# A change to a kernel

A Trainium2 kernel in Tile. Each change is traced through the code before it is run; then its result is given, and at the end why.

## The inputs

From the reference program:

~~~python
kernel_name = 'mk_adj_preln_d4_adj_64_060e91'
~~~

The reference program's inputs, by name, type and shape:

~~~text
x: float32 [4096, 64]
adj: float32 [4096, 4096]
L0_gnn_W: float32 [64, 64]
L0_gnn_b: float32 [64]
L0_gnn_scale: float32 []
L0_gnn_Wq: float32 [64, 64]
L0_gnn_bq: float32 [64]
L0_gnn_scale_q: float32 []
L0_gnn_Wk: float32 [64, 64]
L0_gnn_bk: float32 [64]
L0_gnn_scale_k: float32 []
L0_gnn_att_bias: float32 []
L0_gnn_att_scale: float32 []
L1_gnn_weight: float32 [64, 64]
L1_gnn_bias: float32 [64]
L2_gnn_t: float32 [1]
L3_gnn_W: float32 [64, 128]
~~~

## The kernel

This version passes the check below. Parts that the changes do not touch are left out, as marked.

~~~python
import random
from collections import deque
from contextlib import ExitStack
from types import SimpleNamespace
import concourse.bass as bass
import concourse.tile as tile
from concourse import mybir
from concourse.masks import make_identity
from concourse._compat import with_exitstack
F32 = mybir.dt.float32
BF16 = mybir.dt.bfloat16
FP8 = mybir.dt.float8e4
FP16 = mybir.dt.float16
# ... lines 14 to 18 left out
I32 = mybir.dt.int32
PSUM = bass.MemoryType.PSUM
N = 4096
D = 64
P = 128
NT = N // P
IB = 512
NIB = N // IB
CI = IB // P
CG = 2
NG = NT // CG
QUAD = P // NT
EPS = 1e-5
# ... lines 32 to 42 stand in the diff
    tc: tile.TileContext,
    x: bass.AP,
    adjt: bass.AP,
    vecs: bass.AP,
    wts: bass.AP,
    wnb: bass.AP,
    out: bass.AP,
):
    nc = tc.nc
    cpool = ctx.enter_context(tc.tile_pool(name="const", bufs=1))
    vec = cpool.tile([P, NV], F32, name="vec")
# ... lines 54 to 69 stand in the diff
    nc.vector.memset(eps, EPS)
    eps_up = cpool.tile([P, 1], F32, name="eps_up")
# ... lines 72 to 83 stand in the diff
    exp_s = cpool.tile([P, 3], F32, name="exp_s")
    nc.scalar.activation(exp_s, scal[:, 0:3], AF.Exp)
    tried = cpool.tile([P, 1], F32, name="tried")
    nc.scalar.activation(tried, exp_s[:, 0:1], AF.Sqrt)
    att_a = cpool.tile([P, 1], F32, name="att_a")
    att_c = cpool.tile([P, 1], F32, name="att_c")
# ... lines 90 to 93 left out
    level = cpool.tile([P, 2], F32, name="level")
    for n, unit in enumerate((UNIT, 1.0)):
# ... lines 96 to 102 stand in the diff
    def over_rows(v, r):
        return v.unsqueeze(1).to_broadcast([P, r, v.shape[-1]])
    def model(general):
        sfx = "_g" if general else ""
        stack = ExitStack()
        def pool(name, bufs, on=stack, **kw):
            return on.enter_context(tc.tile_pool(name=name + sfx, bufs=bufs, **kw))
        HR = 8
        ROWS = ((16, 16), (0, 16))
        main = pool("main", 1)
        x_sb = main.tile([P, NT, D], F32, name="x_sb" + sfx)
        rdegs = main.tile([P, NT], F32, name="rdegs" + sfx)
# ... lines 115 to 125 left out
        masks = {}
        def get_mask(mp, ib):
            masks[ib] = mp.tile([P, NT, IB], FP8, name=f"mask{ib}{sfx}")
        loaded = [0]
        def load_masks(n):
            while n and not general and loaded[0] < len(todo) and todo[loaded[0]][0] in masks:
                ib, g = todo[loaded[0]]
                nc.gpsimd.dma_start(out=masks[ib][:, g * CG : (g + 1) * CG, :], in_=adjt[ib, g])
                loaded[0] += 1
                n -= 1
        EARLY = 4
        CHECKED = 3
# ... lines 138 to 148 stand in the diff
        mp0 = pool("mask_a", 1, side="right")
        for ib in order0[:EARLY]:
            get_mask(mp0, ib)
        l0 = ExitStack()
        ck = None if general else pool("ck", 1, l0)
# ... lines 154 to 156 left out
        def rows_tile(name, tag, on=epi, bufs=1, dtype=F32):
            return on.tile([P, CI, D], dtype, tag=name, name=f"{name}{tag}{sfx}", bufs=bufs)
# ... lines 159 to 165 stand in the diff
            elif vector:
                nc.vector.tensor_scalar(asb, acc, scale, None, ALU.mult)
            elif isinstance(scale, float):
                nc.scalar.activation(asb, acc, AF.Copy, scale=scale)
# ... lines 170 to 187 stand in the diff
            if scale is None:
                nc.scalar.copy(v, pt)
            else:
                for c in range(CI):
                    nc.scalar.activation(
                        v[:, c, :], pt[:, c, :], AF.Copy, scale=scale[:, c : c + 1]
# ... lines 194 to 197 left out
        def split(h, s2, rows, steps=2):
            nc.gpsimd.tensor_scalar(s2[:, rows, 0, :], h, 1.0 / STEP, None, ALU.mult)
            for _ in range(steps):
                yield
            nc.vector.scalar_tensor_tensor(
                s2[:, rows, 1, :], s2[:, rows, 0, :], -STEP, h, ALU.mult, ALU.add
            )
        def rsqrt(v, tag, on=epi, n=CI, key=""):
            y, a = (small(f"rs_{a}{key}", tag, on, n) for a in "ya")
            nc.vector.tensor_scalar(
                y.bitcast(I32), v.bitcast(I32), -0.5, 1597463007.0, ALU.mult, ALU.add
            )
            for _ in range(3):
                nc.gpsimd.tensor_tensor(a, y, y, ALU.mult)
                nc.gpsimd.tensor_tensor(a, a, v, ALU.mult)
# ... lines 213 to 222 stand in the diff
                        sq[:, c, :], xr[:, c, :], AF.Copy, scale=-1.0 / D,
                        accum_out=st[:, c : c + 1],
                    )
            else:
# ... lines 227 to 233 stand in the diff
                for c in range(CI):
                    nc.scalar.activation(
                        sq[:, c, :], xc[:, c, :], AF.Square, accum_out=va[:, c : c + 1]
                    )
            else:
                nc.scalar.activation(sq, xc, AF.Square)
                yield
# ... lines 241 to 247 stand in the diff
                yield
                nc.vector.reciprocal(rs, rs)
            else:
                nc.vector.tensor_scalar(va, va, 1.0 / D / up / up, EPS / up / up, ALU.mult, ALU.add)
                rs = rsqrt(va, tag)
                yield
# ... lines 254 to 260 stand in the diff
        def push(job, lag):
            jobs.append([job, lag])
        def step():
            for job in list(jobs):
                if job[0] is not None and next(job[0], jobs) is jobs:
# ... lines 266 to 271 left out
        ready = {}
        def need(layer, t):
            while t // CI not in ready.setdefault(layer, set()):
                assert jobs
                step()
        def drain():
            while jobs:
                step()
        def block(ib):
            return slice(ib * CI, (ib + 1) * CI)
        def load(stream, ib, g, name):
            at = stream.tile([P, CG, IB], F32, tag="at", name=f"{name}_{ib}_{g}{sfx}")
# ... lines 284 to 298 stand in the diff
            k = checks.popleft()
# ... lines 300 to 328 stand in the diff
            more_in()
        brow = pro.tile([P, 3 * D], BF16, name="brow" + sfx)
        ones = pro.tile([P, P], BF16, name="ones" + sfx)
        nc.vector.memset(ones, 1.0)
        def bias_rows():
            v = vec[:, V_B : V_B + 3 * D]
            sel = pro.tile([P, 3], F32, name="sel" + sfx)
            high = pro.tile([P, 3 * D], BF16, name="high" + sfx)
            left, part = (
                pro.tile([P, 3 * D], F32, name=f"brow_{a}{sfx}") for a in ("left", "part")
# ... lines 339 to 341 left out
            for n in range(3):
                nc.gpsimd.tensor_copy(high, v if n == 0 else left)
                to = total if n == 0 else part
# ... lines 345 to 354 left out
            def add(self, engine, us, emit, *after, takes=(), frees=None, at=0.0, form=None):
                part = SimpleNamespace(
                    engine=engine, us=us, emit=emit, after=after, takes=takes, frees=frees, at=at,
                    form=form, n=len(self.parts), then=[], place=None,
                )
                for q in after:
                    q.then.append(part)
                self.parts.append(part)
                return part
# ... lines 364 to 430 left out
        def turn_tile(part, name, shape=(P, CI, P)):
            on, tag = (pm, "pr") if part.place == "pm" else (pa0, "pa")
            return on.tile(list(shape), F32, tag=tag, name=name + sfx)
        def before0(todo, gr, bias):
            v = SimpleNamespace()
            r0, R = ROWS[gr]
            HALF = range(R // HR)
            K, HK = R // 2, HR // 2
            lead = gr == 0
            def add(engine, us, emit, *after, **kw):
                return todo.add(engine, us, emit, *after, **kw)
# ... lines 442 to 515 left out
            def across(frm, name, needs, to, waits=()):
                done = []
                for u in HALF:
                    t = add("PE", 0.7, turned_half(frm, u, name), *needs[u], takes=TURN)
                    done.append(add("ACT", 0.6, laid(to, u, name), t, *waits, frees=t))
                return done
            ht = across(lambda u: v.xc[:, of(u), :], "h", [[x] for x in xn], "ht")
            def product(frm, pairs, n, first, start, name):
                w = n * D
                sets = K if n == 1 else HK
                def emit(_):
                    if start:
                        v.ps = ppro.tile([P, CG, IB], F32, tag="ps", name=f"ps_{name}{gr}{sfx}")
                        for s in range(2):
                            half = slice(s * D, (s + 1) * D)
                            nc.tensor.matmul(
                                v.ps[:, s, 0 : sets * w].rearrange("p (k d) -> p k d", d=w), ones[half, :],
                                brow[half, first : first + w].unsqueeze(1).to_broadcast([D, sets, w]),
                                start=True, stop=False, skip_group_check=True,
                            )
                    for k, pair in pairs:
                        for s in range(2):
                            half = slice(s * D, (s + 1) * D)
                            nc.tensor.matmul(
                                v.ps[:, s, k * w : (k + 1) * w], getattr(v, frm)[half, pair, :],
                                w_sb[half, first : first + w],
                                start=False, stop=True, skip_group_check=True,
                            )
                return emit
# ... lines 545 to 613 left out
            def factors(name, frm, buf, n, scales, frm_parts, waits):
# ... lines 615 to 628 left out
                for j in range(n * len(HALF)):
                    sq.append(
                        add("ACT", 0.57, squares(name, frm, buf, n, j), sg, *waits, *sq[-1:])
# ... lines 632 to 709 left out
        def count_constants():
# ... lines 711 to 726 left out
            own = float(MAX_NEIGH * 128)
# ... lines 728 to 737 left out
        def count_constants_2():
            own = float(MAX_NEIGH * 128)
            for q in range(QUAD):
                at = slice(q * NT, (q + 1) * NT)
                yield
                nc.scalar.activation(beyond[at, at], after[at, at], AF.Relu, scale=-1.0 / 128)
                for n in range(LANES):
# ... lines 745 to 760 stand in the diff
        spare, turn = [], [0]
        edge = [False]
        qts = {}
        def queries_turned(ib, pt):
# ... lines 765 to 769 left out
        def queries_laid(ib, pt):
            qt = work.tile([P, IB], F32, tag="qt", name=f"qt_{ib}{sfx}", bufs=2)
            to = qt.rearrange("p (k c i) -> p k c i", k=CI // 2, c=2)
# ... lines 773 to 778 left out
        def queries(ib):
# ... lines 780 to 783 left out
            pt = pm.tile([P, CI, P], F32, tag="pr", name=f"pq_{ib}{sfx}")
# ... lines 785 to 797 left out
            sq = rows_tile("sq", tag)
# ... lines 799 to 832 left out
        def sigmoids(ps, to=None):
# ... lines 834 to 932 left out
        with tc.manual_schedule():
# ... lines 934 to 951 left out
            for size in sizes:
# ... lines 953 to 971 left out
                for ib, g, att in late:
# ... lines 973 to 978 left out
                    if at == NG - 1:
                        push(rows0(ib, evacuated(ib, acc, 0)), 10)
                    done += 1
                late = now
            edge[0] = True
            if len(checks) % 2:
                check()
# ... lines 986 to 1000 stand in the diff
        def bank(b, name, shape=(P, IB)):
            return banks.tile(list(shape), F32, tag=f"bank{b}", name=name + sfx)
        COUNTS = (0, 1, 2, 5, 6)
        SUMS = (2, 5, 6, 0, 1)
        sums_begun = [0]
        def next_sum(layer, ib):
# ... lines 1007 to 1016 stand in the diff
            for _ in range(steps):
                yield
            pf = pm.tile([P, CI], F32, tag="pr", name="pf")
# ... lines 1020 to 1044 stand in the diff
                for q in range(QUAD):
                    nc.tensor.matmul(
                        pc[q * NT : (q + 1) * NT, :], lane[:, NT - 1 - t : 2 * NT - 1 - t],
                        masks[quad * QUAD + q][:, t, :],
                        start=(t == 0), stop=(t == NT - 1), skip_group_check=True,
# ... lines 1050 to 1052 left out
                if t % 8 == 0:
                    step()
# ... lines 1055 to 1061 stand in the diff
            pw = bank(COUNTS[0], "pw", (P, D))
            nc.tensor.matmul(
# ... lines 1064 to 1066 left out
            bound, steps, turn = (small(f"wn_{a}", "", work1, 1) for a in ("b", "s", "t"))
# ... lines 1068 to 1080 left out
        def degrees_of(quad):
            pd = pm.tile([P, CI, QUAD], F32, tag="pr", name=f"pd_{quad}")
# ... lines 1083 to 1089 left out
            to = rdegs[:, rows].rearrange("p (s c) -> p s c", s=QUAD)
# ... lines 1091 to 1093 left out
        def both(s2, t):
            return s2[:, t, :, :].rearrange("p k d -> p (k d)")
        GROUPS = ((0, 1), (2, 3), (4, 5), (6, 7))
        MOST = 120.0
        many, turns = {}, [0]
# ... lines 1099 to 1101 left out
        def numbered(quad):
            pn = bank(COUNTS[turns[0] % len(COUNTS)], f"pn_{quad}")
            turns[0] += 1
            nc.tensor.matmul(
                pn, beyond, many[quad], start=True, stop=False, skip_group_check=True
# ... lines 1107 to 1116 stand in the diff
                saturate=False,
            )
            for q in range(QUAD):
                rows = slice(q * NT, (q + 1) * NT)
                for n in range(LANES):
                    queue = nc.scalar if n and quad == 0 and q < 2 else nc.sync
# ... lines 1123 to 1126 left out
        def features_apart():
            for n in range(LANES):
                nc.sync.dma_start(
                    out=apart_s[n * NT : (n + 1) * NT, :],
                    in_=s2a[KEPT + n : KEPT + n + 1, :, :, :].rearrange("p t k d -> p t (k d)"),
                )
        def counted(units):
            cnts = []
            for ib, t in units:
                cnt = bank(COUNTS[turns[0] % len(COUNTS)], f"cnt_{ib}_{t}")
# ... lines 1137 to 1143 stand in the diff
                if t < 0:
                    lanes = slice(ib % QUAD * NT, (ib % QUAD + 1) * NT)
                    nc.tensor.matmul(
                        cnt, later[lanes, :], many[ib // QUAD][lanes, :],
                        start=False, stop=True, skip_group_check=True,
                    )
            return cnts
        def weights(units, cnts, k):
# ... lines 1152 to 1158 stand in the diff
                ws.append(w.bitcast(BF16))
            return ws
        with tc.manual_schedule():
            accs = {}
            def products(units, ws):
                for (ib, t), w in zip(units, ws):
# ... lines 1165 to 1171 left out
                    if t < 0:
                        push(rows1(ib, evacuated(ib, accs[ib], 1, level[:, 0:1], False, ib % 2)), 5)
                        if general:
                            drain()
            def giving(blocks):
                for ib in blocks:
                    yield
# ... lines 1179 to 1185 stand in the diff
            if general:
                all_taken(range(QUAD))
# ... lines 1188 to 1194 stand in the diff
                20: scaled, 28: scaled,
            })
            chunks_counted(1, {4: lambda: numbered(0), 16: wide, 24: wide})
            if general:
                drain()
# ... lines 1200 to 1203 left out
            late, k, moved = None, 0, False
            for blocks in GROUPS:
                units = [(ib, t) for t in reversed(range(-1, NT)) for ib in blocks]
                for at in range(0, len(units), CI):
                    now = units[at : at + CI]
                    cnts = counted(now)
                    ws = weights(now, cnts, k)
# ... lines 1211 to 1217 stand in the diff
                    if k == 4 and not general:
                        numbered(1)
                    if not moved and len(ready.get(1, ())) == NIB:
# ... lines 1221 to 1223 left out
                if not general:
                    push(giving(blocks), 2)
# ... lines 1226 to 1295 stand in the diff
            xr, h = x_sb[:, rows, :], fa[:, rows, :]
            nc.vector.scalar_tensor_tensor(xr, h, -0.1 / UP, xr, ALU.mult, ALU.add)
            asb = evacuated(ib, acc, 2, sums_level, third=ib % 3 == 2)
            yield
            yield
            pt = turned(asb, None, tag)
# ... lines 1302 to 1317 left out
            pt = bank(4, f"ph{tag}", (P, CI, P))
# ... lines 1319 to 1323 left out
            ht = epi2.tile([P, CI // 2, P], F32, tag="ht", name=f"ht{tag}{sfx}")
# ... lines 1325 to 1327 left out
            pn = [bank(3 + s, f"pn{tag}_{s}", (P, 2 * CI, D)) for s in range(2)]
            for c in range(CI):
                s, k = c % 2, c // 2
# ... lines 1331 to 1348 stand in the diff
            late = ib == NIB - 2
            asb = evacuated(ib, acc, 3, sums_level, third=ib % 3 == 2)
            yield
            if not late:
                yield
            pt = turned(asb, 3 + ib % 2, tag)
# ... lines 1355 to 1395 stand in the diff
                at = load(stream2, ib, g, "atd")
                for c in range(CI):
                    for d in range(CG):
                        nc.tensor.matmul(
                            pd[:, c : c + 1], at[:, d, c * P : (c + 1) * P], one,
                            start=(g == 0 and c == 0 and d == 0), stop=(g == NG - 1 and d == CG - 1),
                            skip_group_check=True,
                        )
            to = rdegs[:, block(ib)]
# ... lines 1405 to 1426 stand in the diff
        return any_odd
    any_odd = model(False)
    with tc.If(any_odd[0] > 0):
# ... lines 1430 to 1434 left out
):
# ... lines 1436 to 1445 left out
    wnb = np.zeros((D + 1, D + 1), w3.dtype)
    wnb[:D, :D] = w3[:, D:].T
    wnb[D, D] = 1
# ... lines 1449 to 1463 left out
    args = [
        nc.dram_tensor(k, v.shape, mybir.dt.from_np(v.dtype), kind="ExternalInput").ap()
        for k, v in arrays.items()
    ]
    args.append(nc.dram_tensor("out_dram", (P, NT, D), F32, kind="ExternalOutput").ap())
# ... lines 1469 to 1473 left out
~~~

## The check

Each version is built for the chip and then run in the instruction-level simulator with its race detector on. The run must end, and the outputs must be finite and agree with the reference within bounds. A version can fail by a data race, a semaphore race, a deadlock, NaN or inf, wrong values, a read of memory that it has not written, or a refusal by the build. The simulator fills memory that was never written with NaN and refuses most reads of bytes that still belong to an earlier tile. Tile gives a tile its slot at its first write; tiles of one tag take their slots in the order in which the code first writes them, while other ready work may be reordered; a deadlock over slots is found when the kernel is built.

## Change 1, to the kernel above

~~~diff
--- before.py
+++ after.py
@@ -32,11 +32,12 @@
 MAX_NEIGH = 100
 LANES = 2
 KEPT = P - LANES
+MOST_CHECKS = 176
 UP, STEP = 2.0**23, 2.0**11
 V_B, V_BQK, V_BIAS, V_SC = 0, D, 3 * D, 4 * D
 NV = 4 * D + 5
 W_L, W_QK, W_1, W_X = 0, D, 3 * D, 4 * D
-NW = 5 * D
+NW = 3 * D
 @with_exitstack
 def kernel_body(
     ctx: ExitStack,
@@ -54,16 +55,17 @@
     nc.scalar.dma_start(out=vec, in_=vecs.to_broadcast([P, NV]))
     scal = vec[:, V_SC : V_SC + 5]
     bias1 = vec[:, V_BIAS : V_BIAS + D]
-    w_sb = cpool.tile([P, NW], F32, name="w_sb")
-    wxn_sb = cpool.tile([P, 2, D], F32, name="wxn_sb")
-    def weights_in():
+    wln_sb = cpool.tile([P, 3, D], F32, name="wln_sb")
+    def weights_in(w_sb):
         for s in range(2):
-            nc.sync.dma_start(out=w_sb[s * D : (s + 1) * D, :], in_=wts)
+            nc.sync.dma_start(out=w_sb[s * D : (s + 1) * D, :], in_=wts[:, 0:NW])
     def more_in():
         for s in range(2):
             half = slice(s * D, (s + 1) * D)
-            nc.sync.dma_start(out=wxn_sb[half, 0, :], in_=wts[:, W_X : W_X + D])
-            nc.sync.dma_start(out=wxn_sb[half, 1, :], in_=wnb[0:D, 0:D])
+            nc.sync.dma_start(
+                out=wln_sb[half, 0:2, :].rearrange("p s d -> p (s d)"), in_=wts[:, W_1 : W_X + D]
+            )
+            nc.sync.dma_start(out=wln_sb[half, 2, :], in_=wnb[0:D, 0:D])
     one = cpool.tile([P, 1], F32, name="one")
     nc.vector.memset(one, 1.0)
     eps = cpool.tile([P, 1], F32, name="eps")
@@ -72,12 +74,10 @@
     nc.vector.memset(eps_up, EPS / UP / UP)
     ident = cpool.tile([P, P], F32, name="ident")
     make_identity(nc, ident)
-    fold = cpool.tile([P, D], F32, name="fold")
-    nc.vector.tensor_tensor(fold, ident[:, 0:D], ident[:, D:P], ALU.add)
     after = cpool.tile([P, P], BF16, name="after")
     beyond = cpool.tile([P, P], BF16, name="beyond")
-    pair = cpool.tile([P, NT], BF16, name="pair")
-    apart = cpool.tile([P, P], BF16, name="apart")
+    pair = cpool.tile([P, NIB // QUAD, NT], BF16, name="pair")
+    apart = cpool.tile([P, NIB // QUAD, P], BF16, name="apart")
     later = cpool.tile([P, P], BF16, name="later")
     lane = cpool.tile([P, 2 * NT - 1], BF16, name="lane")
     part = cpool.tile([P, QUAD], BF16, name="part")
@@ -96,7 +96,7 @@
         nc.vector.memset(level[0:D, n : n + 1], unit * STEP / UP)
         nc.vector.memset(level[D:P, n : n + 1], unit / UP)
     turn_v = cpool.tile([P, 1], F32, name="turn_v")
-    odd = cpool.tile([P, NIB * NT], F32, name="odd")
+    odd = cpool.tile([P, MOST_CHECKS], F32, name="odd")
     nc.gpsimd.memset(odd, 0.0)
     def bc(col, r):
         return col.unsqueeze(2).to_broadcast([P, r, D])
@@ -138,11 +138,8 @@
         ATTS = 2 if general else 6
         parts = pool("parts", 1)
         s2a = parts.tile([P, NT, 2, D], FP16, name="s2a" + sfx)
-        apart_m = {0: parts.tile([P, QUAD, IB], FP8, name="apart_m0" + sfx)}
-        if not general:
-            nc.gpsimd.memset(apart_m[0][LANES * NT : P, :, :].bitcast(I32), 0)
-        else:
-            nc.vector.memset(apart_m[0][LANES * NT : P, :, :].bitcast(I32), 0)
+        apart_m = parts.tile([P, QUAD, IB], FP8, name="apart_m" + sfx)
+        (nc.vector if general else nc.gpsimd).memset(apart_m.bitcast(I32), 0)
         q_sb = s2a.rearrange("p t k d -> p t (k d)").bitcast(F32)
         epi = pool("epi", 1)
         pm = pool("pm", 1, space=PSUM)
@@ -159,7 +156,7 @@
         def small(name, tag, on=epi, n=CI):
             return on.tile([P, n], F32, tag=name, name=f"{name}{tag}{sfx}")
         def evacuated(ib, acc, layer, scale=None, vector=False, third=False):
-            on, bufs = (epi, 1) if third or layer == 0 else (evac, 2)
+            on, bufs = (epi, 1) if third or layer == 0 else (evac, 2 if general else 1)
             asb = on.tile([P, IB], F32, tag="asb", name=f"asb{layer}_{ib}{sfx}", bufs=bufs)
             if scale is None:
                 nc.scalar.copy(asb, acc)
@@ -170,18 +167,15 @@
             else:
                 nc.scalar.activation(asb, acc, AF.Identity, scale=scale)
             return asb
-        def turned(asb, b, tag, adding=False):
-            shape = (P, CI, D if adding else P)
+        def turned(asb, b, tag):
+            shape = (P, CI, P)
             if b is None:
                 pt = pm.tile(list(shape), F32, tag="pr", name=f"pt{tag}{sfx}")
             else:
                 pt = bank(b, f"pt{tag}", shape)
             for c in range(CI):
                 part = asb[:, c * P : (c + 1) * P]
-                if adding:
-                    nc.tensor.matmul(pt[:, c, :], part, fold, start=True, stop=True)
-                else:
-                    nc.tensor.transpose(pt[:, c, :], part, ident)
+                nc.tensor.transpose(pt[:, c, :], part, ident)
             return pt
         def halves_added(to, asb, pt, scale=None):
             v = asb.rearrange("p (c i) -> p c i", c=CI)
@@ -213,10 +207,15 @@
                 nc.gpsimd.tensor_scalar(a, a, -0.5, 1.5, ALU.mult, ALU.add)
                 nc.gpsimd.tensor_tensor(y, y, a, ALU.mult)
             return y
-        def norm(rows, h, tag, table, up=UP, by_act=False):
-            xr = x_sb[:, rows, :]
+        def norm(rows, h, tag, table, up=UP, by_act=False, xr=None, kept=None, sq=None, pool=False):
             st, va = small("st", tag), small("va", tag)
-            sq = rows_tile("sq", tag)
+            xc = xr
+            if xr is None:
+                xr = x_sb[:, rows, :]
+            if kept is not None:
+                st = kept[0][:, rows]
+            if sq is None:
+                sq = rows_tile("sq", tag)
             if by_act:
                 for c in range(CI):
                     nc.scalar.activation(
@@ -227,7 +226,8 @@
                 nc.vector.tensor_reduce(st, xr, AX.X, ALU.add)
                 nc.vector.tensor_scalar(st, st, -1.0 / D, None, ALU.mult)
             yield
-            xc = rows_tile("xc", tag)
+            if xc is None:
+                xc = rows_tile("xc", tag)
             nc.gpsimd.tensor_tensor(xc, xr, bc(st, CI), ALU.add)
             yield
             if by_act:
@@ -241,7 +241,7 @@
                 nc.vector.tensor_reduce(va, sq, AX.X, ALU.add)
             if table:
                 yield
-                rs = small("rs", tag)
+                rs = small("rs", tag) if kept is None else kept[1][:, rows]
                 nc.scalar.activation(
                     rs, va, AF.Sqrt, bias=eps if up == 1.0 else eps_up, scale=1.0 / D / up / up
                 )
@@ -254,7 +254,13 @@
                 yield
                 yield
             h = xc if h is None else h
-            nc.vector.scalar_tensor_tensor(h, xc, 0.0, bc(rs, CI), ALU.max, ALU.mult)
+            if pool:
+                nc.gpsimd.tensor_scalar(h, xc, 0.0, None, ALU.max)
+                nc.gpsimd.tensor_tensor(h, h, bc(rs, CI), ALU.mult)
+            else:
+                nc.vector.scalar_tensor_tensor(h, xc, 0.0, bc(rs, CI), ALU.max, ALU.mult)
+            if kept is not None:
+                nc.gpsimd.tensor_tensor(st, st, rs, ALU.mult)
             yield
             return h
         jobs = deque()
@@ -284,15 +290,17 @@
             nc.sync.dma_start(out=at, in_=adjt[ib, g])
             return at
         checks = deque(() if general else range(NIB * NT))
-        more = []
+        WIDE = 3
+        more, loads, wide_pool = [None] * WIDE, [0], []
         def lane_of(ib, n):
             return masks[ib][KEPT + n : KEPT + n + 1, :, :]
         def apart_rows(ib, n):
-            return apart_m[ib // QUAD][n * NT : (n + 1) * NT, ib % QUAD, :]
+            at = (ib // QUAD * LANES + n) * NT
+            return apart_m[at : at + NT, ib % QUAD, :]
         def taken(ib):
             for n in range(LANES):
                 nc.sync.dma_start(out=apart_rows(ib, n), in_=lane_of(ib, n))
-        fetched = deque()
+        fetched, made = deque(), [0]
         def fetch(tiles):
             if not checks:
                 return
@@ -300,29 +308,33 @@
             ib, t = divmod(k, NT)
             if tiles == 2 and k % 2 == 0:
                 checks.popleft()
-                at = more[0].tile([P, CG, IB], F32, tag="ckw", name=f"ckw_{k}", bufs=more[1])
+                at = more[loads[0] % len(more)]
+                loads[0] += 1
+                if at is None:
+                    at = wide_pool[0].tile([P, CG, IB], F32, tag="ckw", name=f"ckw_{k}", bufs=WIDE)
                 nc.sync.dma_start(out=at, in_=adjt[ib, t // CG])
             else:
                 at = ck.tile([P, IB], F32, tag="ck", name=f"ck_{k}", bufs=CHECKED)
                 nc.sync.dma_start(out=at, in_=adjt[ib, t // CG][:, t % CG, :])
             fetched.append((k, at))
-        AHEAD = 3
+        ahead = [3]
         def check(tiles=1):
-            for _ in range(1 if tiles == 1 else AHEAD - len(fetched)):
+            for _ in range(1 if tiles == 1 else ahead[0] - len(fetched)):
                 fetch(tiles)
             if fetched:
                 k, at = fetched.popleft()
                 nc.vector.scalar_tensor_tensor(
-                    at, at, 0.0, at, ALU.not_equal, ALU.not_equal, accum_out=odd[:, k : k + 1]
-                )
+                    at, at, 0.0, at, ALU.not_equal, ALU.not_equal, accum_out=odd[:, made[0] : made[0] + 1]
+                )
+                made[0] += 1
         pro_stack = ExitStack()
         work = pool("work0", 1, l0)
         pro = pool("pro", 1, pro_stack, side="right")
         pa0 = pool("pa0", 1, l0, space=PSUM)
         pp = pool("pp0", 2, l0, space=PSUM)
         ppro = pool("pp_p", 1, pro_stack, space=PSUM)
-        if not general:
-            weights_in()
+        w_sb = pro.tile([P, NW], F32, name="w_sb" + sfx)
+        weights_in(w_sb)
         for gr in range(1, len(ROWS)):
             rows_in(gr)
         if not general:
@@ -745,16 +757,18 @@
                     to = slice(n * NT, (n + 1) * NT)
                     yield
                     nc.scalar.activation(later[at, to], beyond[at, at], AF.Copy, scale=-128.0)
-            for n in range(LANES):
-                at = slice(n * NT, (n + 1) * NT)
+            for m in range(NIB // QUAD * LANES):
+                n = m % LANES
+                at, to = (slice(a * NT, (a + 1) * NT) for a in (m, n))
                 eye = ident[at, at]
                 yield
-                nc.scalar.activation(pair[at, :], eye, AF.Copy)
-                yield
-                nc.scalar.activation(apart[at, at], eye, AF.Copy, scale=own)
+                quad = m // LANES
+                nc.scalar.activation(pair[at, quad, :], eye, AF.Copy)
+                yield
+                nc.scalar.activation(apart[at, quad, to], eye, AF.Copy, scale=own)
                 if n > 0:
                     yield
-                    nc.scalar.activation(apart[at, 0:NT], eye, AF.Copy, scale=-128.0)
+                    nc.scalar.activation(apart[at, quad, 0:NT], eye, AF.Copy, scale=-128.0)
             yield
             nc.gpsimd.memset(after[:, KEPT:P], 0.0)
         stream0 = pool("stream0", 1, l0) if general else None
@@ -986,15 +1000,17 @@
             if general:
                 drain()
         l0.close()
-        s2b = None
+        s2b = s23 = None
         parts_b = pool("parts_b", 1)
         fa = parts_b.tile([P, NT, D], F32, name="fa" + sfx)
+        kept = [parts_b.tile([P, NT], F32, name=f"kept{n}{sfx}") for n in range(2)]
         if not general:
-            s2b = parts_b.tile([P, NT, 2, D], FP16, name="s2b")
-            more[:] = pool("ck2", 1), 4
+            s23 = parts_b.tile([P, NT, 4, D], FP16, name="s23")
+            s2b = s23[:, :, 0:2, :]
+            wide_pool.append(pool("ck2", 1))
         evac = pool("evac", 1)
-        apart_m[1] = parts_b.tile([P, QUAD, IB], FP8, name="apart_m1" + sfx)
         apart_s = parts_b.tile([P, 2 * D], FP16, name="apart_s" + sfx)
+        temps = pool("temps", 1)
         l1 = ExitStack()
         work1 = pool("work1", 1, l1)
         banks = pool("banks", 1, space=PSUM)
@@ -1007,10 +1023,8 @@
             sums_begun[0] += 1
             return bank(SUMS[(sums_begun[0] - 1) % len(SUMS)], f"acc{layer}_{ib}")
         def flagged(flag):
-            steps = 7
+            steps = 7 if general else 4
             while checks or fetched:
-                check(2)
-                steps = max(steps - 1, 3)
                 yield
             bad = small("bad", "")[:, 0:1]
             nc.vector.tensor_reduce(bad, odd, AX.X, ALU.add)
@@ -1020,25 +1034,82 @@
             nc.tensor.matmul(pf[0:1, 0:1], bad, one, start=True, stop=True)
             yield
             nc.vector.tensor_scalar(flag, pf[0:1, 0:1], 1.0, None, ALU.min)
+        used, counting = set(), [True]
+        def claim(what):
+            while what in used:
+                yield
+            used.add(what)
+        def turn_of_banks():
+            if not counting[0]:
+                return 4
+            turns[0] += 1
+            return COUNTS[(turns[0] - 1) % len(COUNTS)]
         def rows1(ib, asb):
             tag = f"1_{ib}"
             rows = block(ib)
             xr = x_sb[:, rows, :]
             yield
+            yield from claim("bank")
             pt = pm.tile([P, CI, D], F32, tag="pr", name=f"pr{tag}{sfx}")
             for c in range(CI):
                 nc.tensor.matmul(
-                    pt[:, c, :], asb[:, c * P : (c + 1) * P], w_sb[:, W_1 : W_1 + D],
+                    pt[:, c, :], asb[:, c * P : (c + 1) * P], wln_sb[:, 0, :],
                     start=True, stop=True,
                 )
             yield
             nc.vector.tensor_tensor(xr, xr, pt, ALU.add)
             yield
+            used.discard("bank")
             h = fa[:, rows, :]
-            yield from norm(rows, h, tag, True)
-            if not general:
-                yield from split(h, s2b, rows)
-                ready.setdefault(2, set()).add(ib)
+            if general:
+                yield from norm(rows, h, tag, True)
+                return
+            early, late = ib < NIB - 4, ib >= NIB - 2
+            yield from norm(rows, h, tag, True, kept=kept, pool=early)
+            yield from split(h, s2b, rows)
+            yield
+            if early:
+                nc.gpsimd.tensor_scalar(h, h, -0.1 / UP, None, ALU.mult)
+                nc.gpsimd.tensor_tensor(h, h, xr, ALU.add)
+            else:
+                nc.vector.scalar_tensor_tensor(h, h, -0.1 / UP, xr, ALU.mult, ALU.add)
+            yield
+            scratch = s23[:, rows, 2:4, :].rearrange("p t k d -> p t (k d)").bitcast(F32)
+            yield from norm(rows, h, f"3_{ib}", True, 1.0, late, h, sq=scratch, pool=early)
+            for _ in range(6 if late else 1):
+                yield
+            yield from claim("rows")
+            yield from claim("bank")
+            pt = pm.tile([P, CI, P], F32, tag="pr", name=f"ph_{ib}")
+            for c in range(CI // 2):
+                nc.tensor.transpose(
+                    pt[:, c, :], h[:, 2 * c : 2 * c + 2, :].rearrange("p c d -> p (c d)"), ident
+                )
+            yield
+            ht = temps.tile([P, CI // 2, P], F32, tag="ht", name=f"ht_{ib}")
+            nc.scalar.copy(ht, pt[:, 0 : CI // 2, :])
+            for _ in range(2 if late else 1):
+                yield
+            pn = [
+                pm.tile([P, CI // 2, 2, D], F32, tag="pr", name=f"pn_{ib}_0"),
+                bank(turn_of_banks(), f"pn_{ib}_1", (P, CI // 2, 2, D)),
+            ]
+            v = temps.tile([P, CI, D], F32, tag="two", name=f"v2_{ib}")
+            for c in range(CI):
+                half = slice(c % 2 * D, (c % 2 + 1) * D)
+                nc.tensor.matmul(
+                    pn[c % 2][:, c // 2, :, :].rearrange("p s d -> p (s d)"),
+                    ht[half, c // 2, :],
+                    wln_sb[half, 1:3, :].rearrange("p s d -> p (s d)"), start=True, stop=True,
+                )
+            for n in (1, 0):
+                nc.scalar.copy(h[:, n::2, :], pn[n][:, :, 0, :])
+                nc.scalar.copy(v[:, n::2, :], pn[n][:, :, 1, :])
+            yield
+            used.discard("bank")
+            yield from split(v, s23[:, :, 2:4, :], rows)
+            used.discard("rows")
+            ready.setdefault(2, set()).add(ib)
         def chunks_counted(quad, meanwhile):
             pc = bank(3 + quad, f"many{quad}")
             for t in range(NT):
@@ -1055,7 +1126,7 @@
             many[quad] = work1.tile([P, IB], BF16, name=f"many{quad}{sfx}")
             nc.scalar.copy(many[quad], pc)
         def weights_scaled():
-            wn = wxn_sb[:, 1, :]
+            wn = wln_sb[:, 2, :]
             size = work1.tile([P, D], F32, name="wn_size")
             nc.vector.scalar_tensor_tensor(size, wn, -1.0, wn, ALU.mult, ALU.max)
             yield
@@ -1107,10 +1178,10 @@
             )
             for q in range(QUAD):
                 nc.tensor.matmul(
-                    pn[q * NT : (q + 1) * NT, :], pair, apart_m[quad][:, q, :],
+                    pn[q * NT : (q + 1) * NT, :], pair[:, quad, :], apart_m[:, q, :],
                     start=False, stop=q == QUAD - 1, skip_group_check=True,
                 )
-            two = work1.tile([P, LANES, IB], FP8, tag="two", name=f"two_{quad}{sfx}")
+            two = temps.tile([P, LANES, IB], FP8, tag="two", name=f"two_{quad}{sfx}")
             nc.vector.tensor_scalar(two[:, 0, :], pn, MOST, None, ALU.min, saturate=False)
             nc.vector.scalar_tensor_tensor(
                 two[:, 1, :], pn, MOST, two[:, 0, :], ALU.min, ALU.subtract,
@@ -1137,7 +1208,7 @@
                 turns[0] += 1
                 by, what = after, masks[ib][:, max(t, 0), :]
                 if t < 0:
-                    by, what = apart, apart_m[ib // QUAD][:, ib % QUAD, :]
+                    by, what = apart[:, ib // QUAD, :], apart_m[:, ib % QUAD, :]
                 nc.tensor.matmul(cnt, by, what, start=True, stop=True, skip_group_check=True)
                 cnts.append(cnt)
             for cnt, (ib, t) in zip(cnts, units):
@@ -1152,7 +1223,7 @@
             ws = []
             for s, (cnt, (ib, t)) in enumerate(zip(cnts, units)):
                 w = work1.tile([P, IB], I16, tag=f"w{s}", name=f"w_{ib}_{t}{sfx}", bufs=2)
-                if s == 3 or (s == 1 and k % 5 == 1):
+                if s == 3 or (s == 1 and k % 4 == 1):
                     nc.vector.tensor_scalar(w, cnt, 0.0, None, ALU.max)
                 else:
                     nc.scalar.activation(w, cnt, AF.Relu)
@@ -1179,7 +1250,6 @@
                     given_back(ib)
             bank(COUNTS[-1], "unused")
             nc.gpsimd.memset(apart_s[LANES * NT : P, :], 0.0)
-            nc.gpsimd.memset(apart_m[1][LANES * NT : P, :, :].bitcast(I32), 0)
             def all_taken(blocks):
                 for ib in blocks:
                     taken(ib)
@@ -1188,7 +1258,7 @@
             scaling = iter(()) if general else weights_scaled()
             scaled = lambda: next(scaling, None)
             wide = lambda: check(2)
-            for _ in range(AHEAD):
+            for _ in range(ahead[0]):
                 fetch(2)
             chunks_counted(0, {
                 0: wide, 2: scaled, 8: wide, 12: lambda: all_taken(range(QUAD, NIB)),
@@ -1211,7 +1281,7 @@
                     if late is not None:
                         products(*late)
                     late = now, ws
-                    if k % 5 % 2 == 0 and k >= 4:
+                    if k >= 4 and (k % 2 == 0 or k % 11 == 5):
                         check(2)
                     k += 1
                     step()
@@ -1226,70 +1296,144 @@
             products(*late)
         l1.close()
         l2 = ExitStack()
-        epi2 = pool("epi2", 1, l2)
         stream2 = own_sb = v_sb3 = None
         if general:
+            epi2 = pool("epi2", 1, l2)
             stream2 = pool("stream2", 2, l2)
             own_sb = epi2.tile([P, NT, D], F32, name="own" + sfx)
             v_sb3 = epi2.tile([P, NT, D], F32, name="v3" + sfx)
-        SKEW = 4
-        made, beats, often = [0], [0], [True, False]
+        SKEW = 1
+        summed, beats = [0], [0]
         def beat():
             step()
             beats[0] += 1
-            if often[beats[0] % len(often)]:
+            if beats[0] % 2:
                 check(2)
-        def product(acc, ib, t, s2, layer):
-            need(layer, t)
+        flag, any_odd = None, []
+        LEAD, SPLIT, PAIR = 6, 28, 2
+        BANKS = (2, 5, 6, 0, 1, 3, 4)
+        def pair_begun(n):
+            return bank(BANKS[n % len(BANKS)], f"acc23_{n}", (P, PAIR, 4, D))
+        def both_layers(acc, tile, t, to):
+            ib, c = divmod(tile, CI)
+            need(2, t)
             nc.tensor.matmul(
-                acc, both(s2, t), masks[ib][:, t, :],
-                start=(t == 0), stop=(t == NT - 1), skip_group_check=True,
-            )
-            made[0] += 1
-            if made[0] % 4 == 0:
+                acc[:, to, :, :].rearrange("p k d -> p (k d)"),
+                masks[ib][:, t, c * P : (c + 1) * P],
+                s23[:, t, :, :].rearrange("p k d -> p (k d)"),
+                start=(t == 0 and to == 0), stop=(t == NT - 1), skip_group_check=True,
+            )
+            summed[0] += 1
+            if summed[0] % 8 == 0:
                 beat()
-        def products23(acc, ib, ts, s2, rows32, layer):
-            if general:
+        def rows_begun(tiles, tag):
+            n = len(tiles)
+            h, xm = (
+                ends.tile([P, n, D], F32, tag=a, name=f"{a}_{tag}", bufs=2) for a in ("h", "xm")
+            )
+            for j, t in enumerate(tiles):
+                nc.scalar.activation(
+                    h[:, j, :], x_sb[:, t, :], AF.Relu,
+                    bias=kept[0][:, t : t + 1], scale=kept[1][:, t : t + 1],
+                )
+            nc.gpsimd.tensor_scalar(xm, h, -0.1 / UP, None, ALU.mult)
+            nc.gpsimd.tensor_tensor(xm, xm, x_sb[:, tiles[0] : tiles[0] + n, :], ALU.add)
+            return h, xm
+        def last_rows(acc, tiles, tag, begun=None):
+            n, last = len(tiles), begun is not None
+            h, xm = begun or rows_begun(tiles, tag)
+            high, agg = (
+                ends.tile([P, n, 2, D], F32, tag=a, name=f"{a}_{tag}", bufs=2)
+                for a in ("high", "agg")
+            )
+            y = ends.tile([P, n, D], F32, tag="y", name=f"y_{tag}", bufs=2)
+            inn = ends.tile([P, n], F32, tag="inn", name=f"inn_{tag}", bufs=2)
+            nc.scalar.activation(high, acc[:, 0:n, 0::2, :], AF.Copy, scale=STEP / UP)
+            if not last:
+                yield
+            nc.vector.scalar_tensor_tensor(
+                agg, acc[:, 0:n, 1::2, :], 1.0 / UP, high, ALU.mult, ALU.add
+            )
+            if not last:
+                yield
+            for j, t in enumerate(tiles):
+                nc.vector.scalar_tensor_tensor(
+                    y[:, j, :], agg[:, j, 1, :], rdegs[:, t : t + 1], fa[:, t, :],
+                    ALU.mult, ALU.add,
+                )
+                nc.vector.scalar_tensor_tensor(
+                    high[:, j, 0, :], agg[:, j, 0, :], -0.01 / UP, h[:, j, :],
+                    ALU.mult, ALU.mult, accum_out=inn[:, j : j + 1],
+                )
+            nc.vector.scalar_tensor_tensor(y, y, 0.0, xm, ALU.max, ALU.add)
+            if last:
+                nc.vector.tensor_scalar(
+                    y[:, 0, :], y[:, 0, :], inn[:, 0:1], 1.0, ALU.add, ALU.add
+                )
+            else:
+                nc.vector.tensor_scalar(inn, inn, 1.0, None, ALU.add)
+                yield
+                for j in range(n):
+                    nc.scalar.activation(
+                        y[:, j, :], y[:, j, :], AF.Identity, bias=inn[:, j : j + 1]
+                    )
+                yield
+            rows = slice(tiles[0], tiles[0] + n)
+            (nc.scalar if last else nc.gpsimd).dma_start(out=out[:, rows, :], in_=y)
+            yield
+        def both_summed():
+            nonlocal flag
+            begun = {}
+            for n in range(SPLIT + SKEW * (LEAD - 1)):
+                for p in range(LEAD):
+                    t = n - SKEW * p
+                    if t == 0:
+                        begun[p] = pair_begun(p)
+                    if 0 <= t < SPLIT:
+                        for j in range(PAIR):
+                            both_layers(begun[p], p * PAIR + j, t, j)
+            pairs = NT // PAIR
+            for p in range(pairs):
+                tiles = [p * PAIR + j for j in range(PAIR)]
+                if p < pairs - 1:
+                    acc = begun[p] if p in begun else pair_begun(p)
+                    for t in range(SPLIT if p in begun else 0, NT):
+                        for j in range(PAIR):
+                            both_layers(acc, tiles[j], t, j)
+                    push(last_rows(acc, tiles, p), 3)
+                else:
+                    for j in range(PAIR):
+                        one_tile, tag = tiles[j : j + 1], f"{p}_{j}"
+                        rows = rows_begun(one_tile, tag)
+                        acc = pair_begun(p + j)
+                        for t in range(NT):
+                            both_layers(acc, tiles[j], t, 0)
+                        if j == 0:
+                            any_odd.append(nc.values_load(flag[0:1, 0:1], min_val=0, max_val=1))
+                        push(last_rows(acc, one_tile, tag, rows), 1)
+                if p == pairs - 5:
+                    flag = cpool.tile([1, 1], I32, name="flag")
+                    push(flagged(flag), 1)
+            drain()
+        if not general:
+            with tc.manual_schedule():
+                for n in range(2):
+                    free = q_sb[:, n * NT // 2 : (n + 1) * NT // 2, :]
+                    more.append(free.rearrange("p (c a) d -> p c (a d)", c=CG))
+                ahead[0], counting[0] = 4, False
+                ends = pool("ends", 1, l2)
+                both_summed()
+            l2.close()
+            stack.close()
+            return any_odd
+        def sums(layer, rows32, done):
+            for ib in range(NIB):
+                acc = next_sum(layer, ib)
                 for g in range(NG):
                     gather(acc, rows32, g, load(stream2, ib, g, f"at{layer}"), g)
-            for t in () if general else ts:
-                product(acc, ib, t, s2, layer)
-        def half_summed(acc, ib, u, s2, layer):
-            cols = slice(u * IB // 2, (u + 1) * IB // 2)
-            for t in range(NT):
-                need(layer, t)
-                nc.tensor.matmul(
-                    acc[:, 0 : IB // 2], both(s2, t), masks[ib][:, t, cols],
-                    start=(t == 0), stop=(t == NT - 1), skip_group_check=True,
-                )
-                if t % 8 == 7:
-                    beat()
-        def sums(layer, s2, rows32, done, lead, split):
-            begun = {}
-            for n in range(0 if general else split + SKEW * (lead - 1)):
-                for ib in range(lead):
-                    t = n - SKEW * ib
-                    if t == 0:
-                        begun[ib] = next_sum(layer, ib)
-                    if 0 <= t < split:
-                        product(begun[ib], ib, t, s2, layer)
-            for ib in range(NIB):
-                if ib in begun:
-                    acc = begun[ib]
-                    products23(acc, ib, list(range(split, NT)), s2, rows32, layer)
-                elif layer == 3 and ib == NIB - 1 and not general:
-                    for u in range(2):
-                        acc = next_sum(layer, f"{ib}_{u}")
-                        half_summed(acc, ib, u, s2, layer)
-                        push(last_half(ib, acc, u), 1)
-                    continue
-                else:
-                    acc = next_sum(layer, ib)
-                    products23(acc, ib, list(range(NT)), s2, rows32, layer)
                 done(ib, acc)
-                if general:
-                    drain()
-        sums_level = 1.0 / UP if general else level[:, 1:2]
+                drain()
+        sums_level = 1.0 / UP
         def rows2(ib, acc):
             tag = f"2_{ib}"
             rows = block(ib)
@@ -1331,18 +1475,14 @@
                 half = slice(s * D, (s + 1) * D)
                 nc.tensor.matmul(
                     pn[s][:, 2 * k : 2 * k + 2, :].rearrange("p s d -> p (s d)"), ht[half, k, :],
-                    wxn_sb[half, :, :].rearrange("p s d -> p (s d)"), start=True, stop=True,
-                )
-            yield
-            own = (own_sb if general else fa)[:, rows, :]
-            v = v_sb3[:, rows, :] if general else rows_tile("v", tag, epi2)
+                    wln_sb[half, 1:3, :].rearrange("p s d -> p (s d)"), start=True, stop=True,
+                )
+            yield
+            own, v = own_sb[:, rows, :], v_sb3[:, rows, :]
             for s in range(2):
                 nc.scalar.copy(own[:, s::2, :], pn[s][:, 0 : CI : 2, :])
                 nc.scalar.copy(v[:, s::2, :], pn[s][:, 1 : CI : 2, :])
             yield
-            if not general:
-                yield from split(v, s2a, rows)
-                ready.setdefault(3, set()).add(ib)
         def rows3(ib, acc):
             tag = f"3_{ib}"
             rows = block(ib)
@@ -1355,41 +1495,12 @@
             yield
             y = rows_tile("y", tag, epi2, 2)
             yield from halves_added(y, asb, pt, rdegs[:, rows])
-            own = (own_sb if general else fa)[:, rows, :]
+            own = own_sb[:, rows, :]
             (nc.vector if late else nc.gpsimd).tensor_tensor(y, y, own, ALU.add)
             if not late:
                 yield
             nc.vector.scalar_tensor_tensor(y, y, 0.0, x_sb[:, rows, :], ALU.max, ALU.add)
             (nc.scalar if late else nc.gpsimd).dma_start(out=out[:, rows, :], in_=y)
-        def last_half(ib, acc, u):
-            H = CI // 2
-            asb = [
-                on.tile([P, IB], F32, tag="asb", name=f"asb3_{ib}_{u}{sfx}", bufs=bufs)
-                for on, bufs in ((epi, 1), (evac, 2))
-            ][u]
-            for c in range(H):
-                cols = slice(c * P, (c + 1) * P)
-                nc.scalar.activation(asb[:, cols], acc[:, cols], AF.Identity, scale=sums_level)
-            if u == 0:
-                any_odd.append(nc.values_load(flag[0:1, 0:1], min_val=0, max_val=1))
-                yield
-            y = epi2.tile([P, H, D], F32, name=f"y3_{ib}_{u}{sfx}")
-            pts = [bank(3 + c, f"pt3_{ib}_{u}_{c}", (P, D)) for c in range(H)]
-            first = ib * CI + u * H
-            rows = slice(first, first + H)
-            for c in range(H):
-                nc.tensor.matmul(
-                    pts[c], asb[:, c * P : (c + 1) * P], fold, start=True, stop=True
-                )
-            if u == 0:
-                yield
-            for c in range(H):
-                t = first + c
-                nc.vector.scalar_tensor_tensor(
-                    y[:, c, :], pts[c], rdegs[:, t : t + 1], fa[:, t, :], ALU.mult, ALU.add
-                )
-            nc.vector.scalar_tensor_tensor(y, y, 0.0, x_sb[:, rows, :], ALU.max, ALU.add)
-            (nc.scalar if u else nc.sync).dma_start(out=out[:, rows, :], in_=y)
         def degrees(ib):
             pd = bank(3, f"pdg_{ib}", (P, CI))
             for g in range(NG):
@@ -1405,22 +1516,15 @@
             nc.vector.tensor_scalar(to, pd, 1.0, None, ALU.max)
             nc.vector.reciprocal(to, to)
             nc.vector.tensor_scalar(to, to, turn_v, None, ALU.mult)
-        flag, any_odd = None, []
         with tc.manual_schedule():
             def done2(ib, acc):
                 push(rows2(ib, acc), 6)
             def done3(ib, acc):
-                nonlocal flag
                 push(rows3(ib, acc), 4)
-                if ib == NIB - 3 and not general:
-                    flag = cpool.tile([1, 1], I32, name="flag")
-                    push(flagged(flag), 1)
-            sums(2, s2b, fa, done2, 4, 24)
-            if general:
-                for ib in range(NIB):
-                    degrees(ib)
-            often[:] = [True, False]
-            sums(3, s2a, v_sb3, done3, 4, 28)
+            sums(2, fa, done2)
+            for ib in range(NIB):
+                degrees(ib)
+            sums(3, v_sb3, done3)
             drain()
         l2.close()
         stack.close()
~~~

### Trace

1. The diff, in order.
   - Constants: MOST_CHECKS=176, NW=3*D.
   - `wxn_sb` becomes `wln_sb` [P,3,D]; `w_sb` moves to `pro`; `fold` is removed.
   - `pair` and `apart` gain a quad axis; `odd` has 176 columns; there is one `apart_m`, fully cleared.
   - `evac` has one buffer. `norm` gains kept, xr, sq and pool arguments.
   - Wide checks use three `ckw` slots, plus two halves of `q_sb` later.
   - `s23` [P,NT,4,D] replaces `s2b`; pool `temps` holds tags "ht" and "two".
   - `rows1` does both norms and the last projection, under claims.
   - Layers 2 and 3 are summed together in `both_layers`, with rows in pool `ends`; the general path keeps the old code.

2. Weights. `wts[:, W_1 : W_X + D]` is columns 192 to 320, 128 wide, and fills slots 0 and 1; `wnb` fills slot 2. `rows1` reads slot 0 for W_1 and 1:3 for the X and neighbour weights. `weights_scaled` takes slot 2. `w_sb` keeps columns 0:192, and the only printed use is the prologue product. Every name has a writer.

3. Are the lane rows still matched? For block 5 and n=1, `at = (1*2+1)*32 = 96`. The constants loop with m=3 gives rows 96:128, quad 1, columns 32:64, plus -128 in columns 0:32. For m=0 it is rows 0:32, quad 0. `numbered(0)` reads rows 64:128 of `apart_m` too, either zero or already taken; both are finite and meet the other quad's rows of `pair`. The clears of `pair` and `apart` are in left-out lines, over tiles of unchanged name. The full memset of `apart_m` precedes the DMAs.

4. The in-place second norm. `scratch` is s23[:, rows, 2:4, :], [P,4,128] FP16 viewed as [P,4,64] F32, and the split has used only 0:2. `xc = xr = h`, and GpSimd writes h over itself elementwise, all in SBUF. Later `split(v, s23[:, :, 2:4, :], rows)` overwrites the scratch after its last read. The first norm leaves -mean*rs and rs in `kept`, so Relu(x*rs - mean*rs) rebuilds the same h at scale UP. A per-row constant added by layer 2 drops out in the next mean, so h for layer 3 does not need the layer 2 sum.

5. Single-buffer tags between `rows1` jobs. Take the lag as the stagger between starts; its lines are left out. A job writes va in its step 7 and reads it in 8; in the second norm in 17 and 18. A successor at +5 uses va at 12 and 13. Groups run `range(0, 66, 4)`, 17 batches each; the giving job starts first, so the rows jobs start at 2 and 7, and those of the next group at 19 and 24. The job from 7 uses va at 24 and 25; the one from 19 at 26 and 27. xc spans 5 to 9 and is free for each successor. No overlap arises.

6. Claims: can they circle? One job may hold "rows" and ask for "bank". A holder of "bank" asks for nothing further and discards it after bounded yields. Tag "pr" thus has one live user among these jobs, also where `pn_ib_0` follows `ph_ib` after the `ht` copy. In "two", v is 4*64*4=1024 bytes and the FP8 tile 2*512=1024; the latter is written at the latest near k=4, before any `rows1`. Closed.

7. PSUM. Seven bank tags and one "pr" make 8 banks. A pair accumulator is 2*4*64=512 fp32, one bank. Pairs 0 to 5 take banks 2,5,6,0,1,3, and `turn_of_banks` returns 4 once counting ends. Pair 6 takes bank 4 after pair 0's t=31 has forced every block ready. The two `pn` row tiles lie in different banks.

8. Accumulation bits: `start=(t == 0 and to == 0)`. At t=0, to=0 clears the bank's bits, then to=1 finds its columns clear and overwrites; from t=1 both add. The Trainium skill's PSUM page states this as safe for disjoint columns, with `first_mm` only on the first matmul. A singleton uses to=0, so it starts itself.

9. Values. The lhsT is the mask [P,128] and the moving operand 256 FP16 columns, so rows are destinations. acc 0::2 times STEP/UP plus 1::2 over UP restores both features. `agg[:, j, 1]` with `rdegs` plus `fa` (the own part) is layer 3; `agg[:, j, 0]` against h with -0.01/UP is layer 2's inner product. Each VectorE instruction takes one PSUM tensor at most. The old layer 2 formula is left out.

10. Slots in `ends`, two per tag. The segments are A (h, xm, high), B (agg), C (last read of h, xm, agg), D, E (DMA of y). With stagger 3, job p+1 is at A when p has done C. At the end, `rows_begun` for tile 30 precedes job 14; after 32 matmuls, four beats, job 14 has done C, so tile 31 finds an h slot. If lag were instead a delay before the first advance, this would be tight; the stagger reading fits `next(job[0], ...)` being called without a test of the lag.

11. Check columns. All 256 tiles are checked, and s singles give s+(256-s)/2, which stays within 176 for s up to 96. The singles' calls are left out. Wide checks: 4 in the chunk phase, then even k from 4 to 66 (32) and k=5, 27, 49: 39 in all. The fused phase has 128 beats and 64 checks. For s=96, 80 wide are needed and the rest end near beat 84; `flagged` is pushed near beat 96 and needs about six steps, and `values_load` comes at beat 124. The flag is written first.

12. `ckw` slots at the change to ahead=4. Two loads are pending, and two more are fetched before a pop. If the next index is 0 or 1, four `ckw` tiles exist over three slots, the fourth DMA waiting for a VectorE check printed after it. That DMA sits on SP while the check is on VectorE and needs only an earlier load, so there is no cycle between the queues. With two singles pending from layer 0 the index is 4 and the case does not arise. It would fail if the builder demanded strict order across engines. The `q_sb` halves are 16*64=1024 fp32 each, [2,512], and layer 1's reads of s2a come earlier.

13. Space. `s23` adds 8 KiB, `ht` 1 KiB and `kept` 256 bytes; `ckw` gives back 4 KiB, `evac` 2 KiB, `w_sb` 1.25 KiB. The net is about 2 KiB, and the layer 2 pool is replaced by roughly 7 KiB in `ends`. The total cannot be formed.

14. No certain fault follows. The riskiest new access is the fourth `ckw` tile, closed by the check on VectorE needing only an earlier load; next is the shared-bank start, closed by the `to == 0` order. The forecast is that the version should pass, with slot handling and left-out counts as the remaining doubt.

Verdict before the run: it passes the check (chance of passing: 71 in 100).

### Result

The version passed the check. It also gave the right result on a Trainium2 chip.

## Why change 1 passed

A near version deadlocked:

~~~text
DeadlockException: Deadlock detected!
Tile v_3_4435 (needed by I-4498, InstActivation from kernel.py::239) is waiting for a slot of tag 'two' of pool 'temps' (bufs=1); all of that tag's slots are held by v2_2_4463.
Tile cnt_7_11_4535 (needed by I-4536, InstMatmult from kernel.py::1204) is waiting for a slot of tag 'bank6' of pool 'banks' (bufs=1); all of that tag's slots are held by cnt_6_13_4505.
Tile ckw_144_4631 (needed by I-4632, InstDMACopy from kernel.py::311) is waiting for a slot of tag 'ckw' of pool 'ck2' (bufs=3); all of that tag's slots are held by ckw_138_4494, ckw_140_4525, ckw_142_4582.
[cut]
~~~

From that version to this one (the hunks that bear on the fault; 14 others are left out):

~~~diff
--- before.py
+++ after.py
@@ -1033,5 +1035,9 @@
             yield
             nc.vector.tensor_scalar(flag, pf[0:1, 0:1], 1.0, None, ALU.min)
-        taken_by, counting = [None], [True]
+        used, counting = set(), [True]
+        def claim(what):
+            while what in used:
+                yield
+            used.add(what)
         def turn_of_banks():
             if not counting[0]:
@@ -1048,5 +1050,5 @@
             xr = x_sb[:, rows, :]
             yield
-            yield from bank_taken()
+            yield from claim("bank")
             pt = pm.tile([P, CI, D], F32, tag="pr", name=f"pr{tag}{sfx}")
             for c in range(CI):
@@ -1058,19 +1060,25 @@
             nc.vector.tensor_tensor(xr, xr, pt, ALU.add)
             yield
-            taken_by[0] = None
+            used.discard("bank")
             h = fa[:, rows, :]
             if general:
                 yield from norm(rows, h, tag, True)
                 return
-            yield from norm(rows, h, tag, True, kept=kept)
+            early, late = ib < NIB - 4, ib >= NIB - 2
+            yield from norm(rows, h, tag, True, kept=kept, pool=early)
             yield from split(h, s2b, rows)
             yield
-            nc.vector.scalar_tensor_tensor(h, h, -0.1 / UP, xr, ALU.mult, ALU.add)
-            yield
-            late = ib >= NIB - 2
-            v = temps.tile([P, CI, D], F32, tag="two", name=f"v_{ib}")
-            yield from norm(rows, h, f"3_{ib}", True, 1.0, late, h, sq=v)
-            yield
-            yield from bank_taken()
+            if early:
+                nc.gpsimd.tensor_scalar(h, h, -0.1 / UP, None, ALU.mult)
+                nc.gpsimd.tensor_tensor(h, h, xr, ALU.add)
+            else:
+                nc.vector.scalar_tensor_tensor(h, h, -0.1 / UP, xr, ALU.mult, ALU.add)
+            yield
+            scratch = s23[:, rows, 2:4, :].rearrange("p t k d -> p t (k d)").bitcast(F32)
+            yield from norm(rows, h, f"3_{ib}", True, 1.0, late, h, sq=scratch, pool=early)
+            for _ in range(6 if late else 1):
+                yield
+            yield from claim("rows")
+            yield from claim("bank")
             pt = pm.tile([P, CI, P], F32, tag="pr", name=f"ph_{ib}")
             for c in range(CI // 2):
@@ -1081,7 +1089,6 @@
             ht = temps.tile([P, CI // 2, P], F32, tag="ht", name=f"ht_{ib}")
             nc.scalar.copy(ht, pt[:, 0 : CI // 2, :])
-            yield
-            taken_by[0] = None
-            yield from bank_taken()
+            for _ in range(2 if late else 1):
+                yield
             pn = [
                 pm.tile([P, CI // 2, 2, D], F32, tag="pr", name=f"pn_{ib}_0"),
~~~

The tightest place is tag "two" of pool `temps`, bufs=1. In the near version, job 3 wanted a "two" tile for the squares of its second norm (`name=f"v_{ib}"`, `sq=v`) while job 2 still held the slot with `v2_2`. The message says so: `v_3_4435`, needed by I-4498, an InstActivation, waits on `v2_2_4463`. `v2_2` is freed by its `split`, whose last read is a VectorE instruction. Likely ACT stopped at I-4498, so Relu reads of counts stopped too; PE then waited for bank6, held by `cnt_6_13_4505`. VectorE likely stood in front of that split at an instruction that needed ACT or PE, such as job 3's `tensor_reduce` of those squares or a count; the message is cut and does not name that link.

Here the squares go to `scratch = s23[:, rows, 2:4, :]`, each block's own bytes, so no job takes "two" before it projects. `yield from claim("rows")` precedes the first write of `v2_{ib}`, and `used.discard("rows")` follows `split(v, s23[:, :, 2:4, :], rows)`. The split of one job is thus issued before the next job writes the slot. "rows" is taken before "bank", and a holder of "bank" claims nothing more, so the claims cannot circle. The rule comes from Tile's slots, the code and the message.

The trace in hindsight. The forecast was right. Steps 4 and 6 decided it, though step 6 tests "two" only against the FP8 tile and never says that "rows" keeps `v2` of two jobs apart. Step 13, "The net is about 2 KiB": it omits the removed `apart_m[1]`, 4*512=2048 bytes. With `wln_sb` +256, `fold` -256, `odd` -320, `pair` +64 and `apart` +256, the net is 0 bytes before `ends`. Step 11's "near beat 84" holds as an estimate only for its assumed s=96: 80-39=41 checks on odd beats end at 81, and each single still pending from layer 0 would move that two beats later. Step 5, "in the second norm in 17 and 18", is false for blocks 6 and 7: with `by_act` they write va in step 16 and read it in 17, and still no overlap arises. Step 1, "`evac` has one buffer", holds only outside the general path, which keeps two. Steps 5 and 10 rested on a guessed lag, step 11 on unprinted single checks. The pass settles space, the fourth `ckw` tile, `ends` slots and the number of checks for this build.

To carry over. When interleaved row jobs share a one-buffer tag, list every tile of that tag in one job, and check that the last read of each is issued before another job's first write, with no in-order engine stopped between them.
